# A change to a kernel

A Trainium2 kernel in raw Bass. Each change is traced through the code before it is run; then its result is given, and at the end why.

## The inputs

From the reference program:

~~~python
kernel_name = 'mk_xattn_seq_d1_seqx_r8_5d478d'
_drawn_inputs = setup_inputs
def setup_inputs(seed: int=0):
    np.random.seed(seed)
    _w = jnp.asarray
    def _rec_inputs():
        import jax
        import jax.numpy as jnp
        _rk = jax.random.key(seed)
        x = -0.0002928 + 1 * jax.random.normal(jax.random.fold_in(_rk, 1), (1, 1024, 128), jnp.float32)
        _lenS = 1024 - jax.random.randint(jax.random.fold_in(_rk, 7), (1,), 0, max(1, 1024 // 4) + 1, jnp.int32)
        _lenS2 = 6404 - jax.random.randint(jax.random.fold_in(_rk, 8), (1,), 0, max(1, 6404 // 4) + 1, jnp.int32)
        _ctx_1024P = jax.random.normal(jax.random.fold_in(_rk, 11), (1, 16, 128), jnp.float32)
        _ctx_1024c = jax.random.dirichlet(jax.random.fold_in(_rk, 511), 0.3 * jnp.ones((16,), jnp.float32), (1, 6404))
        _ctx_1024t = jnp.einsum('bsk,bkd->bsd', _ctx_1024c, _ctx_1024P)
        _ctx_1024t = _ctx_1024t * jax.lax.rsqrt(jnp.mean(jnp.square(_ctx_1024t)) + 1e-12) * 0.953939
        ctx_1024 = -1.39393e-06 + 0.999914 * (_ctx_1024t + 0.3 * jax.random.normal(jax.random.fold_in(_rk, 611), (1, 6404, 128), jnp.float32))
        return (x, ctx_1024)
    x, ctx_1024 = _rec_inputs()
    def _L0_xattn_setup():
        import jax, jax.numpy as jnp
        import numpy as np
        N_HEADS, D_MODEL, D_K, D_V = (16, 128, 64, 64)
        B, S = (2, 256)
        key = jax.random.key(seed)
        k = jax.random.split(key, 7)
        s = 1.0 / np.sqrt(D_MODEL)
        return {'input_Q': jax.random.normal(k[0], (B, S, D_MODEL), jnp.float32), 'input_K': jax.random.normal(k[1], (B, S, D_MODEL), jnp.float32), 'input_V': jax.random.normal(k[2], (B, S, D_MODEL), jnp.float32), 'W_Q': jax.random.normal(k[3], (D_MODEL, N_HEADS * D_K), jnp.float32) * s, 'W_K': jax.random.normal(k[4], (D_MODEL, N_HEADS * D_K), jnp.float32) * s, 'W_V': jax.random.normal(k[5], (D_MODEL, N_HEADS * D_V), jnp.float32) * s, 'W_O': jax.random.normal(k[6], (N_HEADS * D_V, D_MODEL), jnp.float32) * s}
    _L0_xattn_all = _L0_xattn_setup()
    _L0_xattn_in = {k: v for k, v in _L0_xattn_all.items() if k in ('W_Q', 'W_K', 'W_V', 'W_O')}
    del _L0_xattn_all
    return {'x': x, 'ctx_1024': ctx_1024, 'L0_xattn_W_Q': _L0_xattn_in['W_Q'], 'L0_xattn_W_K': _L0_xattn_in['W_K'], 'L0_xattn_W_V': _L0_xattn_in['W_V'], 'L0_xattn_W_O': _L0_xattn_in['W_O']}
def setup_inputs(seed=0):
    import zlib
    import numpy as np
    out = dict(_drawn_inputs(seed))
    spreads = {}
    factors = {}
    for name, (base, spread) in spreads.items():
        noise = np.random.default_rng([zlib.crc32(name.encode()), seed]).standard_normal(out[name].shape)
        drawn = base * np.exp(spread * noise) if base else spread * noise
        out[name] = jnp.asarray(drawn.astype(out[name].dtype))
    for name, factor in factors.items():
        out[name] = (out[name] * factor).astype(out[name].dtype)
    return out
~~~

## The kernel

This version passes the check below.

~~~python
import concourse.bass as bass
from concourse import mybir
from contextlib import ExitStack
F32 = mybir.dt.float32
I32 = mybir.dt.int32
ALU = mybir.AluOpType
ACT = mybir.ActivationFunctionType
AX = mybir.AxisListType
def cross_attention_kernel(nc: bass.Bass, xT: bass.AP, x: bass.AP, ctxT: bass.AP, w_q: bass.AP,
                           w_k: bass.AP, w_v: bass.AP, w_o: bass.AP, out: bass.AP):
    D, NQ = xT.shape
    NK = ctxT.shape[1]
    HD = w_q.shape[1]
    DH = 64
    PAIRS = HD // (2 * DH)
    SCALE = float(DH) ** -0.5
    P = 128
    QH = 512
    NQH = NQ // QH
    QT = NQ // P
    PASSES = PAIRS * NQH
    CHUNKS = -(-NK // P)
    LAST_KEYS = NK - (CHUNKS - 1) * P
    UNITS = PASSES * CHUNKS
    BLOCK = 4
    BK = BLOCK * P
    FULL_BLOCKS = NK // BK
    TAIL_KEYS = NK - FULL_BLOCKS * BK
    TAIL_CHUNKS = CHUNKS - FULL_BLOCKS * BLOCK
    TAIL_COLS = TAIL_CHUNKS * P
    BLOCKS = FULL_BLOCKS + 1
    KEY_COLS = CHUNKS * P
    TAIL_AT = FULL_BLOCKS * BK
    AHEAD = 2
    RING = 4
    EPS = 1e-5
    WARM_UP = 2
    SUM_MOST, SUM_LEAST = 1e20, 1e-20
    INV_PIECES = 2
    INV_STEPS = (3, 5)
    LIMIT_STEPS = (7, 9)
    assert NQH == 2 and BLOCKS == 13 and TAIL_CHUNKS == 3 and QT == 8
    def work_at(t, c):
        pair, h = t // 2, t % 2
        if c == 0 and t > 0:
            return ("d", t - 1, 0)
        if h == 0:
            if t == 0 and c in (0, 1, 7):
                return {0: ("k", 0, 1), 1: ("v", 0, 1), 7: ("q", 0, 1)}[c]
            if c % 4 == 2 and (c + 6) // 4 < BLOCKS:
                return ("k", pair, (c + 6) // 4)
            if c % 4 == 0 and c >= 4 and (c + 4) // 4 < BLOCKS:
                return ("v", pair, (c + 4) // 4)
        elif pair + 1 < PAIRS and c in (34, 36, 38, 40, 42, 44):
            n = (c - 34) // 2
            return (("q", "q", "k", "v", "k", "v")[n], pair + 1, (0, 1, 0, 0, 1, 1)[n])
        return None
    FIRST = [("k", 0, 0), ("q", 0, 0), ("v", 0, 0)]
    COUNT = {}
    for found in FIRST + [work_at(t, c) for t in range(PASSES) for c in range(CHUNKS)] + [("d", PASSES - 1, 0)]:
        if found is not None:
            COUNT[found] = len(COUNT) + 1
    ctx = ExitStack()
    with ctx:
        def sb(name, shape, dt=F32):
            return ctx.enter_context(nc.sbuf_tensor(name, shape, dt))
        def pb(name, shape):
            return ctx.enter_context(nc.psum_tensor(name, shape, F32))
        def sem(name):
            return ctx.enter_context(nc.semaphore(name))
        xT_sb = sb("xT_sb", [P, NQ])
        x_sb = sb("x_sb", [P, QT, D])
        wo_sb = sb("wo_sb", [P, PAIRS, D])
        wq_sb = sb("wq_sb", [P, HD])
        wk_sb = sb("wk_sb", [P, HD])
        wv_sb = sb("wv_sb", [P, HD])
        ctx_all = sb("ctx_all", [P, KEY_COLS])
        k_all = sb("k_all", [P, KEY_COLS])
        v_all = sb("v_all", [P, CHUNKS, 2 * DH])
        q_sb = sb("q_sb", [P, 2, NQ])
        probs = sb("probs", [P, RING, 2 * QH])
        sums = sb("sums", [P, 2, 2 * QH])
        o_a = sb("o_a", [P, QH])
        o_b = sb("o_b", [P, QH])
        inv_sum = sb("inv_sum", [P, QH])
        limits = sb("limits", [P, 2, PASSES])
        attn = sb("attn", [P, PAIRS, NQ])
        y = sb("y", [P, QT, D])
        stats = sb("stats", [P, QT, 6])
        mean_var = sb("mean_var", [P, QT, 2])
        inv_var = sb("inv_var", [P, QT])
        rstd = sb("rstd", [P, QT])
        ones = sb("ones", [P, DH])
        extremes = sb("extremes", [P, 2])
        in_range = sb("in_range", [P, 2])
        exact = sb("exact", [P, 1])
        use_general = sb("use_general", [1, 1], I32)
        g_row = k_all[:, 0:KEY_COLS]
        g_w = sb("g_w", [P, 3, 2 * DH])
        g_q = sb("g_q", [P, P])
        g_k = sb("g_k", [P, BK])
        g_v = sb("g_v", [P, 2 * DH])
        g_p = sb("g_p", [P, P])
        g_pT = sb("g_pT", [P, P])
        g_acc = sb("g_acc", [P, P])
        g_max = sb("g_max", [P, 1])
        g_bias = sb("g_bias", [P, 1])
        g_sum = sb("g_sum", [P, 1])
        g_inv = sb("g_inv", [P, 1])
        identity = sb("identity", [P, P])
        s_ps = pb("s_ps", [P, 2, 2 * QH])
        o_ps = pb("o_ps", [P, 2, QH])
        w_ps = pb("w_ps", [P, 2, QH])
        kq_ps, v_ps = w_ps[:, 0, :], w_ps[:, 1, :]
        y_ps = [s_ps[:, 0, 0:D], s_ps[:, 0, QH:QH + D], s_ps[:, 1, 0:D], s_ps[:, 1, QH:QH + D],
                o_ps[:, 0, 0:D], o_ps[:, 1, 0:D], w_ps[:, 0, 0:D], w_ps[:, 1, 0:D]]
        x_loaded = [sem(f"x_loaded{i}") for i in range(NQH)]
        xres_loaded = sem("xres_loaded")
        ctx_loaded = [sem(f"ctx_loaded{i}") for i in range(BLOCKS)]
        first_w_loaded = {kind: sem(f"first_w{kind}_loaded") for kind in "kqv"}
        rest_w_loaded = sem("rest_w_loaded")
        zeros_ready = sem("zeros_ready")
        consts_ready = sem("consts_ready")
        work_done = sem("work_done")
        work_half = sem("work_half")
        work_ready = sem("work_ready")
        scores_ready = sem("scores_ready")
        probs_ready = sem("probs_ready")
        sums_done = sem("sums_done")
        pv_done = sem("pv_done")
        o_a_ready = sem("o_a_ready")
        o_b_ready = sem("o_b_ready")
        o_added = sem("o_added")
        inv_ready = sem("inv_ready")
        limits_done = sem("limits_done")
        norm_done = sem("norm_done")
        last_norm_done = sem("last_norm_done")
        y_done = sem("y_done")
        y_taken = sem("y_taken")
        ln_step = sem("ln_step")
        table_loaded = sem("table_loaded")
        inv_var_ready = sem("inv_var_ready")
        rstd_ready = sem("rstd_ready")
        ln_done = sem("ln_done")
        stored = sem("stored")
        identity_ready = sem("identity_ready")
        range_step = sem("range_step")
        exact_ready = sem("exact_ready")
        exact_counted = sem("exact_counted")
        choice_ready = sem("choice_ready")
        g_w_loaded = sem("g_w_loaded")
        g_ctx_loaded = sem("g_ctx_loaded")
        g_q_done = sem("g_q_done")
        g_q_ready = sem("g_q_ready")
        g_k_done = sem("g_k_done")
        g_k_ready = sem("g_k_ready")
        g_s_done = sem("g_s_done")
        g_taken = sem("g_taken")
        g_row_step = sem("g_row_step")
        g_exp_done = sem("g_exp_done")
        g_p_ready = sem("g_p_ready")
        g_vp_done = sem("g_vp_done")
        g_vp_ready = sem("g_vp_ready")
        g_pv_done = sem("g_pv_done")
        g_attn_done = sem("g_attn_done")
        def part(n):
            return slice(n * DH, (n + 1) * DH)
        def cols_in(b):
            return TAIL_COLS if b == FULL_BLOCKS else BK
        def banks_of(found):
            if found == FIRST[1]:
                return [o_ps[:, 0, :], o_ps[:, 1, :]]
            if found == FIRST[2]:
                return [s_ps[:, 1, 0:QH], s_ps[:, 1, QH:2 * QH]]
            return [w_ps[:, 0, :], w_ps[:, 1, :]]
        def target_of(found):
            kind, at, b = found
            if kind == "k":
                return k_all[:, b * BK:b * BK + cols_in(b)], cols_in(b)
            if kind == "v":
                n = cols_in(b) // P
                return v_all[:, b * BLOCK:b * BLOCK + n, :].rearrange("p n d -> p (n d)"), cols_in(b)
            if kind == "q":
                return q_sb[:, at % 2, b * QH:(b + 1) * QH], QH
            return inv_sum[:, :], QH
        G_CHUNKS_TAIL = TAIL_CHUNKS
        TAIL_SLOT = FULL_BLOCKS
        G_BLOCKS = BLOCKS
        G_TAKES = G_BLOCKS + CHUNKS
        def g_loops(eng, per_pair, per_tile, per_head):
            with eng.Fori(0, PAIRS) as pair:
                per_pair(pair)
                with eng.Fori(0, QT) as t:
                    per_tile(pair, t)
                    for head in range(2):
                        per_head(pair, t, head, 2 * QT * pair + 2 * t + head)
        def g_blocks(eng, body):
            with eng.Fori(0, FULL_BLOCKS) as b:
                body(b, 0)
            body(FULL_BLOCKS, TAIL_SLOT)
        def g_nothing(*_):
            pass
        def if_general(eng, program):
            eng.wait_ge(choice_ready, 1)
            chosen = eng.value_load(use_general[0:1, 0:1], min_val=0, max_val=1)
            with eng.If(chosen > 0):
                program()
        block = ctx.enter_context(nc.Block())
        @block.sync
        def _(sp):
            def load_ctx(b):
                n = TAIL_KEYS if b == FULL_BLOCKS else BK
                sp.dma_start(ctx_all[:, b * BK:b * BK + n], ctxT[:, b * BK:b * BK + n]).then_inc(ctx_loaded[b], 16)
            sp.dma_start(wk_sb[:, 0:2 * DH], w_k[:, 0:2 * DH]).then_inc(first_w_loaded["k"], 16)
            load_ctx(0)
            sp.dma_start(wv_sb[:, 0:2 * DH], w_v[:, 0:2 * DH]).then_inc(first_w_loaded["v"], 16)
            for b in range(1, BLOCKS):
                load_ctx(b)
            for w_sb, w in ((wq_sb, w_q), (wk_sb, w_k), (wv_sb, w_v)):
                sp.dma_start(w_sb[:, 2 * DH:HD], w[:, 2 * DH:HD]).then_inc(rest_w_loaded, 16)
            sp.dma_start(x_sb[:, :, :], x.rearrange("(t p) d -> p t d", p=P)).then_inc(xres_loaded, 16)
            sp.dma_start(wo_sb[:, :, :], w_o.rearrange("(t p) d -> p t d", p=P)).then_inc(xres_loaded, 16)
            def general():
                def load_weights(pair):
                    sp.wait_ge(g_taken, G_TAKES * 2 * QT * pair + 1)
                    for n, w in enumerate((w_q, w_k, w_v)):
                        sp.dma_start(g_w[:, n, :], w[:, bass.ds(pair * 2 * DH, 2 * DH)]).then_inc(g_w_loaded, 16)
                def load_blocks(pair, t, head, n):
                    for taken, step in ((0, 1), (G_BLOCKS, BLOCK)):
                        with sp.Fori(0, FULL_BLOCKS) as b:
                            sp.wait_ge(g_taken, G_TAKES * n + b * step + taken + 1)
                            sp.dma_start(ctx_all[:, 0:BK], ctxT[:, bass.ds(b * BK, BK)]).then_inc(g_ctx_loaded, 16)
                g_loops(sp, load_weights, g_nothing, load_blocks)
            def store(turn):
                for n in range(QT // 2):
                    sp.wait_ge(ln_done, QT * turn + 2 * n + 2)
                    sp.dma_start(out_t[:, 2 * n:2 * n + 2, :], y[:, 2 * n:2 * n + 2, :]).then_inc(stored, 16)
            def general_and_store():
                general()
                store(1)
                sp.wait_ge(stored, 2 * 16 * (QT // 2))
            out_t = out.rearrange("(t p) d -> p t d", p=P)
            store(0)
            sp.wait_ge(stored, 16 * (QT // 2))
            if_general(sp, general_and_store)
        @block.gpsimd
        def _(pool):
            nc.gpsimd.memset(ctx_all[:, NK:KEY_COLS], 0.0).then_inc(consts_ready, 1)
            nc.gpsimd.memset(ones[:, :], 1.0).then_inc(consts_ready, 1)
            nc.gpsimd.memset(identity[:, :], 0.0).then_inc(identity_ready, 1)
            pool.wait_ge(identity_ready, 1)
            nc.gpsimd.affine_select(out=identity[:, :], in_=identity[:, :], compare_op=ALU.not_equal, fill=1.0,
                                    base=0, pattern=[[-1, P]], channel_multiplier=1).then_inc(identity_ready, 1)
            for t in range(PASSES - 1):
                pair, h = t // 2, t % 2
                pool.wait_ge(o_a_ready, t + 1)
                pool.wait_ge(o_b_ready, t + 1)
                nc.gpsimd.tensor_tensor(out=o_b[:, :], in0=o_a[:, :], in1=o_b[:, :], op=ALU.add).then_inc(o_added, 1)
                pool.wait_ge(o_added, t + 1)
                pool.wait_ge(inv_ready, INV_PIECES * (t + 1))
                nc.gpsimd.tensor_tensor(out=attn[:, pair, h * QH:(h + 1) * QH], in0=o_b[:, :], in1=inv_sum[:, :],
                                        op=ALU.mult).then_inc(norm_done, 1)
        @block.tensor
        def _(pe):
            def scores(u):
                t, c = u // CHUNKS, u % CHUNKS
                pair, h = t // 2, t % 2
                if u >= 2:
                    pe.wait_ge(probs_ready, u - 1)
                if u == 0:
                    pe.wait_ge(work_ready, COUNT["q", 0, 0])
                if u == 1:
                    pe.wait_ge(work_ready, COUNT["v", 0, 0])
                if c == 0 and u > 0:
                    pe.wait_ge(work_ready, COUNT["q", pair, h])
                if c % BLOCK == 0 and h == 0:
                    pe.wait_ge(work_ready, COUNT["k", pair, c // BLOCK])
                for half in range(2):
                    for head in range(2):
                        last = nc.tensor.matmul(s_ps[part(half), u % 2, head * QH:(head + 1) * QH],
                                                k_all[part(head), c * P + half * DH:c * P + (half + 1) * DH],
                                                q_sb[part(head), pair % 2, h * QH:(h + 1) * QH], start=True, stop=True)
                last.then_inc(scores_ready, 1)
            def product(u):
                t, c = u // CHUNKS, u % CHUNKS
                if c == 0 and t > 0:
                    pe.wait_ge(o_a_ready, t)
                    pe.wait_ge(o_b_ready, t)
                if c % BLOCK == 0 and t % 2 == 0:
                    pe.wait_ge(work_ready, COUNT["v", t // 2, c // BLOCK])
                pe.wait_ge(probs_ready, u + 1)
                for rows in range(2):
                    for head in range(2):
                        last = nc.tensor.matmul(o_ps[part(head), rows, :], v_all[part(rows), c, part(head)],
                                                probs[part(rows), u % RING, head * QH:(head + 1) * QH],
                                                start=(c == 0), stop=(c == CHUNKS - 1))
                last.then_inc(pv_done, 1)
            def work(found):
                kind, at, b = found
                banks = banks_of(found)
                if found not in FIRST:
                    pe.wait_ge(work_ready, COUNT[found] - 1)
                if kind in "kqv":
                    if at == 0:
                        pe.wait_ge(first_w_loaded[kind], 16)
                    else:
                        pe.wait_ge(rest_w_loaded, 48)
                if kind in "kv" and at == 0:
                    pe.wait_ge(ctx_loaded[b], 16)
                    if b == FULL_BLOCKS:
                        pe.wait_ge(consts_ready, 2)
                if kind == "q" and at == 0:
                    pe.wait_ge(x_loaded[b], 16)
                if kind == "d":
                    pe.wait_ge(sums_done, CHUNKS * (at + 1))
                if kind == "v":
                    for m in range(cols_in(b) // P):
                        for rows in range(2):
                            for half in range(2):
                                at_key = b * BK + m * P + half * DH
                                last = nc.tensor.matmul(banks[rows][part(half), m * P:(m + 1) * P],
                                                        ctx_all[part(rows), at_key:at_key + DH],
                                                        wv_sb[part(rows), at * P:(at + 1) * P], start=True, stop=True)
                    last.then_inc(work_done, 1)
                    return
                for rows in range(2):
                    for head in range(2):
                        if kind == "k":
                            weights = wk_sb[part(rows), at * P + head * DH:at * P + (head + 1) * DH]
                            moving = ctx_all[part(rows), b * BK:b * BK + cols_in(b)]
                        elif kind == "q":
                            weights = wq_sb[part(rows), at * P + head * DH:at * P + (head + 1) * DH]
                            moving = xT_sb[part(rows), b * QH:(b + 1) * QH]
                        else:
                            weights = ones[part(rows), :]
                            moving = sums[part(rows), at % 2, head * QH:(head + 1) * QH]
                        n = target_of(found)[1]
                        last = nc.tensor.matmul(banks[rows][part(head), 0:n], weights, moving, start=True, stop=True)
                last.then_inc(work_done, 1)
            pe.wait_ge(consts_ready, 2)
            pe.wait_ge(zeros_ready, 1)
            for _ in range(WARM_UP):
                nc.tensor.matmul(s_ps[0:DH, 0, 0:QH], ones[:, :], o_a[:, :], start=True, stop=True)
            for found in FIRST:
                work(found)
            for u in range(AHEAD):
                scores(u)
            for u in range(UNITS):
                if u + AHEAD < UNITS:
                    scores(u + AHEAD)
                found = work_at(u // CHUNKS, u % CHUNKS)
                if found is not None:
                    work(found)
                product(u)
            work(("d", PASSES - 1, 0))
            def project_output(t, pairs):
                for pair in pairs:
                    last = nc.tensor.matmul(y_ps[t], attn[:, pair, t * P:(t + 1) * P], wo_sb[:, pair, :],
                                            start=(pair == 0), stop=(pair == PAIRS - 1))
                return last
            pe.wait_ge(xres_loaded, 32)
            pe.wait_ge(norm_done, PASSES - 1)
            pe.wait_ge(probs_ready, UNITS)
            for t in range(QT // 2):
                project_output(t, range(PAIRS)).then_inc(y_done, 1)
            pe.wait_ge(o_added, PASSES)
            for t in (4, 5):
                project_output(t, range(PAIRS - 1))
            pe.wait_ge(work_ready, COUNT["d", PASSES - 1, 0])
            for t in (6, 7):
                project_output(t, range(PAIRS - 1))
            pe.wait_ge(last_norm_done, 1)
            for t in range(QT // 2, QT):
                project_output(t, [PAIRS - 1]).then_inc(y_done, 1)
            pe.wait_ge(y_taken, QT)
            pe.wait_ge(exact_ready, 1)
            nc.tensor.matmul(s_ps[0:1, 0, 0:1], exact[:, :], ones[:, 0:1], start=True, stop=True).then_inc(exact_counted, 1)
            def general():
                pe.wait_ge(identity_ready, 2)
                def queries(pair, t):
                    pe.wait_ge(g_w_loaded, 48 * pair + 48)
                    pe.wait_ge(g_taken, G_TAKES * 2 * QT * pair + G_TAKES * 2 * t + 1)
                    nc.tensor.matmul(kq_ps[:, 0:P], g_w[:, 0, :], xT_sb[:, bass.ds(t * P, P)],
                                     start=True, stop=True).then_inc(g_q_done, 1)
                def head_of_tile(pair, t, head, n):
                    rows = slice(head * DH, (head + 1) * DH)
                    def block_scores(b, slot):
                        if slot != TAIL_SLOT:
                            pe.wait_ge(g_ctx_loaded, n * (32 * FULL_BLOCKS) + b * 16 + 16)
                        pe.wait_ge(g_q_ready, QT * pair + t + 1)
                        pe.wait_ge(g_taken, G_TAKES * n + b + 1)
                        cols, at = (TAIL_COLS, TAIL_AT) if slot == TAIL_SLOT else (BK, 0)
                        nc.tensor.matmul(kq_ps[:, 0:cols], g_w[:, 1, :], ctx_all[:, at:at + cols],
                                         start=True, stop=True).then_inc(g_k_done, 1)
                        pe.wait_ge(g_k_ready, G_BLOCKS * n + b + 1)
                        nc.tensor.matmul(s_ps[:, 0, 0:cols], g_q[rows, :], g_k[rows, 0:cols],
                                         start=True, stop=True).then_inc(g_s_done, 1)
                    g_blocks(pe, block_scores)
                    def block_product(b, slot):
                        if slot != TAIL_SLOT:
                            pe.wait_ge(g_ctx_loaded, n * (32 * FULL_BLOCKS) + b * 16 + (16 * FULL_BLOCKS + 16))
                        for m in range(G_CHUNKS_TAIL if slot == TAIL_SLOT else BLOCK):
                            k = CHUNKS * n + BLOCK * b + m
                            pe.wait_ge(g_p_ready, k + 1)
                            cols = (TAIL_AT if slot == TAIL_SLOT else 0) + m * P
                            nc.tensor.matmul(v_ps[:, 0:2 * DH], ctx_all[:, cols:cols + P], g_w[:, 2, :],
                                             start=True, stop=True)
                            nc.tensor.transpose(kq_ps[:, 0:P], g_p[:, :], identity[:, :]).then_inc(g_vp_done, 1)
                            pe.wait_ge(g_vp_ready, k + 1)
                            nc.tensor.matmul(o_ps[rows, 0, 0:P], g_v[:, rows], g_pT[:, :],
                                             start=True, stop=True).then_inc(g_pv_done, 1)
                    g_blocks(pe, block_product)
                g_loops(pe, g_nothing, queries, head_of_tile)
                pe.wait_ge(g_attn_done, 2 * QT * PAIRS)
                for t in range(QT):
                    project_output(t, range(PAIRS)).then_inc(y_done, 1)
            if_general(pe, general)
        @block.scalar
        def _(act):
            def exps(u):
                if u >= RING:
                    act.wait_ge(pv_done, u - RING + 1)
                    act.wait_ge(sums_done, u - RING + 1)
                act.wait_ge(scores_ready, u + 1)
                nc.scalar.activation(probs[:, u % RING, :], s_ps[:, u % 2, :], ACT.Exp, scale=SCALE).then_inc(probs_ready, 1)
            def take_half(found):
                target, n = target_of(found)
                if found[0] == "d" and found[1] > 0:
                    act.wait_ge(norm_done, found[1])
                    act.wait_ge(limits_done, 2 * found[1])
                act.wait_ge(work_done, COUNT[found])
                nc.scalar.activation(target, banks_of(found)[0][:, 0:n], ACT.Copy).then_inc(work_half, 1)
            act.dma_start(wq_sb[:, 0:2 * DH], w_q[:, 0:2 * DH]).then_inc(first_w_loaded["q"], 16)
            for h in range(NQH):
                act.dma_start(xT_sb[:, h * QH:(h + 1) * QH], xT[:, h * QH:(h + 1) * QH]).then_inc(x_loaded[h], 16)
            for found in FIRST:
                take_half(found)
            for u in range(AHEAD):
                exps(u)
            for u in range(UNITS):
                t, c = u // CHUNKS, u % CHUNKS
                if u + AHEAD < UNITS:
                    exps(u + AHEAD)
                found = work_at(t, c)
                if found is not None:
                    take_half(found)
                if c == CHUNKS - 1:
                    act.wait_ge(pv_done, u + 1)
                    if t > 0:
                        act.wait_ge(norm_done, t)
                    nc.scalar.activation(o_a[:, :], o_ps[:, 0, :], ACT.Copy).then_inc(o_a_ready, 1)
            take_half(("d", PASSES - 1, 0))
            def general():
                def head_of_tile(pair, t, head, n):
                    def copy_k(b, slot):
                        cols = TAIL_COLS if slot == TAIL_SLOT else BK
                        act.wait_ge(g_k_done, G_BLOCKS * n + b + 1)
                        nc.scalar.activation(g_k[:, 0:cols], kq_ps[:, 0:cols], ACT.Copy).then_inc(g_k_ready, 1)
                    g_blocks(act, copy_k)
                    act.wait_ge(g_row_step, 5 * n + 2)
                    nc.scalar.activation(g_row[:, 0:NK], g_row[:, 0:NK], ACT.Exp, bias=g_bias[:, 0:1], scale=SCALE,
                                         accum_out=g_sum[:, 0:1]).then_inc(g_exp_done, 1)
                    def copy_vp(b, slot):
                        for m in range(G_CHUNKS_TAIL if slot == TAIL_SLOT else BLOCK):
                            act.wait_ge(g_vp_done, CHUNKS * n + BLOCK * b + m + 1)
                            nc.scalar.activation(g_v[:, :], v_ps[:, 0:2 * DH], ACT.Copy)
                            nc.scalar.activation(g_pT[:, :], kq_ps[:, 0:P], ACT.Copy).then_inc(g_vp_ready, 1)
                    g_blocks(act, copy_vp)
                g_loops(act, g_nothing, g_nothing, head_of_tile)
            def roots(turn):
                for n in range(QT // 2):
                    act.wait_ge(inv_var_ready, QT // 2 * turn + n + 1)
                    ts = slice(2 * n, 2 * n + 2)
                    nc.scalar.activation(rstd[:, ts], inv_var[:, ts], ACT.Sqrt).then_inc(rstd_ready, 1)
            def general_and_roots():
                general()
                roots(1)
            act.wait_ge(consts_ready, 2)
            nc.scalar.activation(rstd[:, 0:1], ones[:, 0:1], ACT.Sqrt).then_inc(table_loaded, 1)
            act.wait_ge(table_loaded, 1)
            roots(0)
            if_general(act, general_and_roots)
        @block.vector
        def _(dve):
            nc.vector.memset(o_a[:, :], 0.0).then_inc(zeros_ready, 1)
            def add_half(found):
                target, n = target_of(found)
                dve.wait_ge(work_half, COUNT[found])
                nc.vector.tensor_tensor(out=target, in0=target, in1=banks_of(found)[1][:, 0:n],
                                        op=ALU.add).then_inc(work_ready, 1)
            def add_sums(u):
                t, c = u // CHUNKS, u % CHUNKS
                rows = LAST_KEYS if c == CHUNKS - 1 else P
                dve.wait_ge(probs_ready, u + 1)
                if c == 0:
                    nc.vector.tensor_copy(sums[:, t % 2, :], probs[:, u % RING, :]).then_inc(sums_done, 1)
                else:
                    dve.wait_ge(sums_done, u)
                    nc.vector.tensor_tensor(out=sums[0:rows, t % 2, :], in0=sums[0:rows, t % 2, :],
                                            in1=probs[0:rows, u % RING, :], op=ALU.add).then_inc(sums_done, 1)
            def invert_sums(t, n):
                w = QH // INV_PIECES
                dve.wait_ge(work_ready, COUNT["d", t, 0])
                nc.vector.reciprocal(inv_sum[:, n * w:(n + 1) * w], inv_sum[:, n * w:(n + 1) * w]).then_inc(inv_ready, 1)
            def find_limit(t, n):
                dve.wait_ge(inv_ready, INV_PIECES * (t + 1))
                nc.vector.tensor_reduce(out=limits[:, n, t:t + 1], in_=inv_sum[:, :], axis=AX.X,
                                        op=(ALU.add, ALU.min)[n]).then_inc(limits_done, 1)
            for found in FIRST:
                add_half(found)
            for u in range(AHEAD):
                add_sums(u)
            for u in range(UNITS):
                t, c = u // CHUNKS, u % CHUNKS
                if c == CHUNKS - 1 and t < PASSES - 1:
                    dve.wait_ge(pv_done, u + 1)
                    if t > 0:
                        dve.wait_ge(norm_done, t)
                    nc.vector.tensor_copy(o_b[:, :], o_ps[:, 1, :]).then_inc(o_b_ready, 1)
                if u + AHEAD < UNITS:
                    add_sums(u + AHEAD)
                found = work_at(t, c)
                if found is not None:
                    add_half(found)
                if t > 0 and c in INV_STEPS:
                    invert_sums(t - 1, INV_STEPS.index(c))
                if t > 0 and c in LIMIT_STEPS:
                    find_limit(t - 1, LIMIT_STEPS.index(c))
            last = PASSES - 1
            dve.wait_ge(o_a_ready, PASSES)
            dve.wait_ge(pv_done, UNITS)
            nc.vector.tensor_tensor(out=o_a[:, :], in0=o_a[:, :], in1=o_ps[:, 1, :], op=ALU.add).then_inc(o_added, 1)
            add_half(("d", last, 0))
            for n in range(INV_PIECES):
                invert_sums(last, n)
            dve.wait_ge(o_added, PASSES)
            dve.wait_ge(inv_ready, INV_PIECES * PASSES)
            nc.vector.tensor_tensor(out=attn[:, PAIRS - 1, QH:NQ], in0=o_a[:, :], in1=inv_sum[:, :],
                                    op=ALU.mult).then_inc(last_norm_done, 1)
            def layer_norm(turn):
                STEPS = 5
                for n in range(QT // 2):
                    before = STEPS * (QT // 2 * turn + n)
                    tiles = (2 * n, 2 * n + 1)
                    for t in tiles:
                        dve.wait_ge(y_done, QT * turn + t + 1)
                        nc.vector.tensor_tensor(out=y[:, t, :], in0=y_ps[t], in1=x_sb[:, t, :],
                                                op=ALU.add).then_inc(y_taken, 1)
                    for t in tiles:
                        dve.wait_ge(y_taken, QT * turn + t + 1)
                        nc.vector.bn_stats(stats[:, t, :], y[:, t, :]).then_inc(ln_step, 1)
                    for m, t in enumerate(tiles):
                        dve.wait_ge(ln_step, before + m + 1)
                        nc.vector.bn_aggr(mean_var[:, t, :], stats[:, t, :]).then_inc(ln_step, 1)
                    dve.wait_ge(ln_step, before + 4)
                    ts = slice(2 * n, 2 * n + 2)
                    nc.vector.tensor_scalar(out=inv_var[:, ts], in0=mean_var[:, ts, 1], scalar1=EPS, scalar2=None,
                                            op0=ALU.add).then_inc(ln_step, 1)
                    dve.wait_ge(ln_step, before + 5)
                    nc.vector.reciprocal(inv_var[:, ts], inv_var[:, ts]).then_inc(inv_var_ready, 1)
                    dve.wait_ge(rstd_ready, QT // 2 * turn + n + 1)
                    for t in tiles:
                        nc.vector.tensor_scalar(out=y[:, t, :], in0=y[:, t, :], scalar1=mean_var[:, t, 0:1],
                                                scalar2=rstd[:, t:t + 1], op0=ALU.subtract,
                                                op1=ALU.mult).then_inc(ln_done, 1)
            dve.wait_ge(xres_loaded, 32)
            layer_norm(0)
            for n in range(2):
                find_limit(last, n)
            dve.wait_ge(limits_done, 2 * PASSES)
            for n, extreme in enumerate((ALU.add, ALU.min)):
                nc.vector.tensor_reduce(out=extremes[:, n:n + 1], in_=limits[:, n, :], axis=AX.X,
                                        op=extreme).then_inc(range_step, 1)
            dve.wait_ge(range_step, 2)
            for n, (bound, within) in enumerate(((1 / SUM_LEAST, ALU.is_lt), (1 / SUM_MOST, ALU.is_ge))):
                nc.vector.tensor_scalar(out=in_range[:, n:n + 1], in0=extremes[:, n:n + 1], scalar1=bound, scalar2=None,
                                        op0=within).then_inc(range_step, 1)
            dve.wait_ge(range_step, 4)
            nc.vector.tensor_tensor(out=exact[:, :], in0=in_range[:, 0:1], in1=in_range[:, 1:2],
                                    op=ALU.mult).then_inc(exact_ready, 1)
            dve.wait_ge(exact_counted, 1)
            nc.vector.tensor_scalar(out=use_general[:, :], in0=s_ps[0:1, 0, 0:1], scalar1=P - 0.5, scalar2=None,
                                    op0=ALU.is_lt).then_inc(choice_ready, 1)
            def general():
                dve.wait_ge(norm_done, PASSES - 1)
                dve.sem_inc(g_taken, 1)
                nc.vector.memset(g_row[:, NK:KEY_COLS], 0.0)
                def queries(pair, t):
                    dve.wait_ge(g_q_done, QT * pair + t + 1)
                    nc.vector.tensor_copy(g_q[:, :], kq_ps[:, 0:P]).then_inc(g_q_ready, 1)
                def head_of_tile(pair, t, head, n):
                    rows = slice(head * DH, (head + 1) * DH)
                    def take_scores(b, slot):
                        cols = TAIL_KEYS if slot == TAIL_SLOT else BK
                        dve.wait_ge(g_s_done, G_BLOCKS * n + b + 1)
                        nc.vector.tensor_copy(g_row[:, bass.ds(b * BK, cols)], s_ps[:, 0, 0:cols]).then_inc(g_taken, 1)
                    g_blocks(dve, take_scores)
                    dve.wait_ge(g_taken, G_TAKES * n + (G_BLOCKS + 1))
                    nc.vector.tensor_reduce(out=g_max[:, :], in_=g_row[:, 0:NK], axis=AX.X,
                                            op=ALU.max).then_inc(g_row_step, 1)
                    dve.wait_ge(g_row_step, 5 * n + 1)
                    nc.vector.tensor_scalar(out=g_bias[:, :], in0=g_max[:, :], scalar1=-SCALE, scalar2=None,
                                            op0=ALU.mult).then_inc(g_row_step, 1)
                    dve.wait_ge(g_exp_done, n + 1)
                    nc.vector.reciprocal(g_inv[:, :], g_sum[:, :]).then_inc(g_row_step, 1)
                    dve.wait_ge(g_row_step, 5 * n + 3)
                    nc.vector.tensor_scalar(out=g_row[:, 0:NK], in0=g_row[:, 0:NK], scalar1=g_inv[:, 0:1], scalar2=None,
                                            op0=ALU.mult).then_inc(g_row_step, 1)
                    dve.wait_ge(g_row_step, 5 * n + 4)
                    nc.vector.memset(g_acc[rows, :], 0.0).then_inc(g_row_step, 1)
                    def take_products(b, slot):
                        for m in range(G_CHUNKS_TAIL if slot == TAIL_SLOT else BLOCK):
                            nc.vector.tensor_copy(g_p[:, :], g_row[:, bass.ds(b * BK + m * P, P)]).then_inc(g_p_ready, 1)
                            dve.wait_ge(g_row_step, 5 * n + 5)
                            dve.wait_ge(g_pv_done, CHUNKS * n + BLOCK * b + m + 1)
                            dve.wait_ge(g_taken, G_TAKES * n + BLOCK * b + (G_BLOCKS + m + 1))
                            nc.vector.tensor_tensor(out=g_acc[rows, :], in0=g_acc[rows, :], in1=o_ps[rows, 0, 0:P],
                                                    op=ALU.add).then_inc(g_taken, 1)
                    g_blocks(dve, take_products)
                    dve.wait_ge(g_taken, G_TAKES * n + (G_TAKES + 1))
                    nc.vector.tensor_copy(attn[rows, bass.ds(pair, 1), bass.ds(t * P, P)].rearrange("p a q -> p (a q)"),
                                          g_acc[rows, :]).then_inc(g_attn_done, 1)
                g_loops(dve, g_nothing, queries, head_of_tile)
            def general_and_norm():
                general()
                dve.wait_ge(stored, 16 * (QT // 2))
                layer_norm(1)
            if_general(dve, general_and_norm)
def kernel(**inputs):
    import numpy as np
    import concourse.bacc as bacc
    from concourse import mybir as mb
    from concourse.bass_utils import run_bass_kernel_spmd
    x = np.asarray(inputs["x"])[0]
    context = np.asarray(inputs["ctx_1024"])[0]
    arrays = {
        "in_xT": np.ascontiguousarray(x.T),
        "in_x": np.ascontiguousarray(x),
        "in_ctxT": np.ascontiguousarray(context.T),
        "in_wq": np.ascontiguousarray(inputs["L0_xattn_W_Q"]),
        "in_wk": np.ascontiguousarray(inputs["L0_xattn_W_K"]),
        "in_wv": np.ascontiguousarray(inputs["L0_xattn_W_V"]),
        "in_wo": np.ascontiguousarray(inputs["L0_xattn_W_O"]),
    }
    nc = bacc.Bacc("TRN2", target_bir_lowering=False, num_devices=1)
    args = [nc.dram_tensor(n, a.shape, mb.dt.from_np(a.dtype), kind="ExternalInput").ap() for n, a in arrays.items()]
    out = nc.dram_tensor("out_0", x.shape, mb.dt.from_np(x.dtype), kind="ExternalOutput").ap()
    cross_attention_kernel(nc, *args, out)
    r = run_bass_kernel_spmd(nc, [arrays], core_ids=[0])
    return r.results[0]["out_0"].reshape(1, *x.shape)
~~~

## The check

Each version is built for the chip and then run in the instruction-level simulator with its race detector on. The run must end, and the outputs must be finite and agree with the reference within bounds. A version can fail by a data race, a semaphore race, a deadlock, NaN or inf, wrong values, a read of memory that it has not written, or a refusal by the build. The simulator fills memory that was never written with NaN and refuses most reads of bytes that still belong to an earlier tile. The race detector takes semaphore waits and drains, with what follows from them, as order. Queue order serves between TensorE's matmuls and transposes, except in the row-tile case below; on another engine it does not order a compute instruction's write after an earlier compute instruction's read, whatever the distance. It also counts as data races, when nothing orders them, two engines on one PSUM bank and 32-partition quadrant, reads included; two matmuls from different row tiles of one tiling mode into one bank and quadrant; and two Pool instructions in which different Q7 cores both read or both write the same 16 partitions, the cores being counted from each operand's start partition. A wait on an engine's compute instruction covers its earlier compute instructions. Most reads of SBUF or PSUM bytes last written under another tensor's name are refused, padding included.

## Change 1, to the kernel above

~~~diff
--- before.py
+++ after.py
@@ -34,7 +34,7 @@
     AHEAD = 2
     RING = 4
     EPS = 1e-5
-    WARM_UP = 2
+    WARM_UP = 3
     SUM_MOST, SUM_LEAST = 1e20, 1e-20
     INV_PIECES = 2
     INV_STEPS = (3, 5)
@@ -55,7 +55,8 @@
             n = (c - 34) // 2
             return (("q", "q", "k", "v", "k", "v")[n], pair + 1, (0, 1, 0, 0, 1, 1)[n])
         return None
-    FIRST = [("k", 0, 0), ("q", 0, 0), ("v", 0, 0)]
+    FIRST = [("a", 0, 0), ("q", 0, 0), ("k", 0, 0), ("v", 0, 0)]
+    WHOLE = FIRST[:2]
     COUNT = {}
     for found in FIRST + [work_at(t, c) for t in range(PASSES) for c in range(CHUNKS)] + [("d", PASSES - 1, 0)]:
         if found is not None:
@@ -116,6 +117,7 @@
                 o_ps[:, 0, 0:D], o_ps[:, 1, 0:D], w_ps[:, 0, 0:D], w_ps[:, 1, 0:D]]
         x_loaded = [sem(f"x_loaded{i}") for i in range(NQH)]
         xres_loaded = sem("xres_loaded")
+        chunk_loaded = sem("chunk_loaded")
         ctx_loaded = [sem(f"ctx_loaded{i}") for i in range(BLOCKS)]
         first_w_loaded = {kind: sem(f"first_w{kind}_loaded") for kind in "kqv"}
         rest_w_loaded = sem("rest_w_loaded")
@@ -168,15 +170,26 @@
         def cols_in(b):
             return TAIL_COLS if b == FULL_BLOCKS else BK
         def banks_of(found):
-            if found == FIRST[1]:
+            if found == FIRST[0]:
+                return [s_ps[:, 1, 0:QH], s_ps[:, 1, 0:QH]]
+            if found in (FIRST[1], FIRST[3]):
                 return [o_ps[:, 0, :], o_ps[:, 1, :]]
-            if found == FIRST[2]:
-                return [s_ps[:, 1, 0:QH], s_ps[:, 1, QH:2 * QH]]
             return [w_ps[:, 0, :], w_ps[:, 1, :]]
+        def first_key(found):
+            return P if found == FIRST[2] else 0
+        def pieces_of(found):
+            one, two = banks_of(found)
+            if found == FIRST[0]:
+                return one[part(0), 0:P], k_all[part(0), 0:P], two[part(1), 0:P], k_all[part(1), 0:P]
+            w = QH // 2
+            return one[:, 0:w], q_sb[:, 0, 0:w], two[:, 0:w], q_sb[:, 0, w:QH]
         def target_of(found):
             kind, at, b = found
+            if kind == "a":
+                return k_all[:, 0:P], P
             if kind == "k":
-                return k_all[:, b * BK:b * BK + cols_in(b)], cols_in(b)
+                skip = first_key(found)
+                return k_all[:, b * BK + skip:b * BK + cols_in(b)], cols_in(b) - skip
             if kind == "v":
                 n = cols_in(b) // P
                 return v_all[:, b * BLOCK:b * BLOCK + n, :].rearrange("p n d -> p (n d)"), cols_in(b)
@@ -212,7 +225,8 @@
                 n = TAIL_KEYS if b == FULL_BLOCKS else BK
                 sp.dma_start(ctx_all[:, b * BK:b * BK + n], ctxT[:, b * BK:b * BK + n]).then_inc(ctx_loaded[b], 16)
             sp.dma_start(wk_sb[:, 0:2 * DH], w_k[:, 0:2 * DH]).then_inc(first_w_loaded["k"], 16)
-            load_ctx(0)
+            sp.dma_start(ctx_all[:, 0:P], ctxT[:, 0:P]).then_inc(chunk_loaded, 16)
+            sp.dma_start(ctx_all[:, P:BK], ctxT[:, P:BK]).then_inc(ctx_loaded[0], 16)
             sp.dma_start(wv_sb[:, 0:2 * DH], w_v[:, 0:2 * DH]).then_inc(first_w_loaded["v"], 16)
             for b in range(1, BLOCKS):
                 load_ctx(b)
@@ -269,11 +283,12 @@
                     pe.wait_ge(probs_ready, u - 1)
                 if u == 0:
                     pe.wait_ge(work_ready, COUNT["q", 0, 0])
-                if u == 1:
-                    pe.wait_ge(work_ready, COUNT["v", 0, 0])
+                    pe.wait_ge(work_half, COUNT["q", 0, 0])
                 if c == 0 and u > 0:
                     pe.wait_ge(work_ready, COUNT["q", pair, h])
-                if c % BLOCK == 0 and h == 0:
+                if u == 1:
+                    pe.wait_ge(work_ready, COUNT["k", 0, 0])
+                if u > 0 and c % BLOCK == 0 and h == 0:
                     pe.wait_ge(work_ready, COUNT["k", pair, c // BLOCK])
                 for half in range(2):
                     for head in range(2):
@@ -298,6 +313,23 @@
             def work(found):
                 kind, at, b = found
                 banks = banks_of(found)
+                if kind == "a":
+                    pe.wait_ge(first_w_loaded["k"], 16)
+                    pe.wait_ge(chunk_loaded, 16)
+                    nc.tensor.matmul(banks[0][:, 0:P], wk_sb[:, 0:P], ctx_all[:, 0:P],
+                                     start=True, stop=True).then_inc(work_done, 1)
+                    return
+                if found in WHOLE:
+                    pe.wait_ge(first_w_loaded["q"], 16)
+                    pe.wait_ge(x_loaded[0], 16)
+                    for n in range(2):
+                        last = nc.tensor.matmul(banks[n][:, 0:QH // 2], wq_sb[:, 0:P],
+                                                xT_sb[:, n * (QH // 2):(n + 1) * (QH // 2)], start=True, stop=True)
+                    last.then_inc(work_done, 1)
+                    return
+                if found == FIRST[3]:
+                    pe.wait_ge(work_half, COUNT["q", 0, 0])
+                    pe.wait_ge(work_ready, COUNT["q", 0, 0])
                 if found not in FIRST:
                     pe.wait_ge(work_ready, COUNT[found] - 1)
                 if kind in "kqv":
@@ -327,7 +359,7 @@
                     for head in range(2):
                         if kind == "k":
                             weights = wk_sb[part(rows), at * P + head * DH:at * P + (head + 1) * DH]
-                            moving = ctx_all[part(rows), b * BK:b * BK + cols_in(b)]
+                            moving = ctx_all[part(rows), b * BK + first_key(found):b * BK + cols_in(b)]
                         elif kind == "q":
                             weights = wq_sb[part(rows), at * P + head * DH:at * P + (head + 1) * DH]
                             moving = xT_sb[part(rows), b * QH:(b + 1) * QH]
@@ -340,11 +372,12 @@
             pe.wait_ge(consts_ready, 2)
             pe.wait_ge(zeros_ready, 1)
             for _ in range(WARM_UP):
-                nc.tensor.matmul(s_ps[0:DH, 0, 0:QH], ones[:, :], o_a[:, :], start=True, stop=True)
-            for found in FIRST:
+                nc.tensor.matmul(s_ps[0:DH, 0, 0:QH // 2], ones[:, :], o_a[:, 0:QH // 2], start=True, stop=True)
+            for found in FIRST[:3]:
                 work(found)
-            for u in range(AHEAD):
-                scores(u)
+            scores(0)
+            work(FIRST[3])
+            scores(1)
             for u in range(UNITS):
                 if u + AHEAD < UNITS:
                     scores(u + AHEAD)
@@ -429,14 +462,18 @@
                     act.wait_ge(norm_done, found[1])
                     act.wait_ge(limits_done, 2 * found[1])
                 act.wait_ge(work_done, COUNT[found])
-                nc.scalar.activation(target, banks_of(found)[0][:, 0:n], ACT.Copy).then_inc(work_half, 1)
+                mine = banks_of(found)[0][:, 0:n]
+                if found in WHOLE:
+                    mine, target, _, _ = pieces_of(found)
+                nc.scalar.activation(target, mine, ACT.Copy).then_inc(work_half, 1)
             act.dma_start(wq_sb[:, 0:2 * DH], w_q[:, 0:2 * DH]).then_inc(first_w_loaded["q"], 16)
             for h in range(NQH):
                 act.dma_start(xT_sb[:, h * QH:(h + 1) * QH], xT[:, h * QH:(h + 1) * QH]).then_inc(x_loaded[h], 16)
-            for found in FIRST:
+            for found in FIRST[:3]:
                 take_half(found)
-            for u in range(AHEAD):
-                exps(u)
+            exps(0)
+            take_half(FIRST[3])
+            exps(1)
             for u in range(UNITS):
                 t, c = u // CHUNKS, u % CHUNKS
                 if u + AHEAD < UNITS:
@@ -485,6 +522,11 @@
             nc.vector.memset(o_a[:, :], 0.0).then_inc(zeros_ready, 1)
             def add_half(found):
                 target, n = target_of(found)
+                if found in WHOLE:
+                    _, _, mine, target = pieces_of(found)
+                    dve.wait_ge(work_done, COUNT[found])
+                    nc.vector.tensor_copy(target, mine).then_inc(work_ready, 1)
+                    return
                 dve.wait_ge(work_half, COUNT[found])
                 nc.vector.tensor_tensor(out=target, in0=target, in1=banks_of(found)[1][:, 0:n],
                                         op=ALU.add).then_inc(work_ready, 1)
~~~

### Trace

1. Hunks in order.
- `WARM_UP` 2→3.
- `FIRST` becomes a, q, k, v. `COUNT`: a=1, q00=2, k00=3, v00=4; later items shift by one.
- New semaphore `chunk_loaded`.
- `banks_of`: "a" uses `s_ps[:, 1, 0:QH]`; q00 and v00 both use `o_ps`; k00 uses `w_ps`. New `first_key`, `pieces_of`; `target_of` for k00 is `k_all[:, 128:512]`, 384 columns.
- The ctx block 0 load is split: 0:128 on `chunk_loaded`, 128:512 on `ctx_loaded[0]`.
- `scores`: u=0 waits `work_ready` 2 and `work_half` 2; u=1 waits `work_ready` 3; the v00 wait is removed.
- `work`: full-array matmuls for "a" and q00; v00 waits for both q00 copies; k00 moving operand starts at 128.
- PE order: warm-up on 256 columns, a, q, k, scores(0), v, scores(1).
- ACT order: take a, q, k, exps(0), take v, exps(1).
- DVE `add_half` for `WHOLE` copies from PSUM after `work_done`.

2. Banks. `s_ps` is 2×1024 fp32 = 4 banks: slot 0 is banks 0,1; slot 1 is banks 2,3. `o_ps` is banks 4,5; `w_ps` banks 6,7. The warm-up writes bank 0, partitions 0:64, reading `o_a[:, 0:256]`, zeroed before `zeros_ready`. The operands are a subset of written bytes.

3. Work "a". The matmul is `wk_sb[:, 0:128]` [128,128] against `ctx_all[:, 0:128]`, out bank 2 columns 0:128, after `first_w_loaded["k"]` 16 and `chunk_loaded` 16. Output partitions 0:64 are head 0, 64:128 head 1, the layout `scores` reads by `k_all[part(head), ...]`. ACT copies `one[part(0), 0:P]` and DVE `two[part(1), 0:P]`, both after `work_done` 1. Do the two engines collide in bank 2? ACT reads quadrants 0,1, DVE quadrants 2,3. The Trainium skill, "PSUM — Partial Sum Buffer", states that different quadrants of one bank may be accessed at the same time. The SBUF targets are disjoint partitions, and each copy keeps its source partitions.

4. Work q00. Two matmuls [128,128]×[128,256] write bank 4 and bank 5, columns 0:256, after `first_w_loaded["q"]` and `x_loaded[0]` (xT columns 0:512). ACT copies bank 4 to `q_sb[:, 0, 0:256]`, DVE copies bank 5 to `q_sb[:, 0, 256:512]`, each after `work_done` 2. Separate banks, separate columns; together they fill 0:512.

5. Work k00. Four 64×64-tile matmuls, 384 columns, row tile 0 into bank 6, row tile 1 into bank 7, after `ctx_loaded[0]`, which covers exactly columns 128:512. ACT copies bank 6 after `work_done` 3; DVE adds bank 7 after `work_half` 3. `k_all` 0:128 from "a" plus 128:512 covers block 0. For pair 1, `("k",1,0)` differs from `FIRST[2]`, so skip is 0 and 512 columns are written.

6. scores(0). It reads `k_all[:, 0:128]` and `q_sb[:, 0, 0:512]`. `work_half` 2 is ACT's a and q copies; `work_ready` 2 is DVE's a and q copies. Each semaphore has one incrementing engine, in `COUNT` order, so each value has one meaning. It writes banks 0,1 with row tile = head. Is row tile 1 or 0 colliding with the warm-up in bank 0? The warm-up is K=128, M=64, another tiling mode, and it precedes the q00 matmul whose `work_done` lies behind `work_half` 2. Head 0 goes to bank 0, head 1 to bank 1, so the row tiles have their own banks.

7. Work v00. It overwrites banks 4,5 columns 0:512. The q00 readers are covered by `pe.wait_ge(work_half, COUNT["q", 0, 0])` and the matching `work_ready` wait. It reads `ctx_all` 0:512: 128:512 by `ctx_loaded[0]`; 0:128 by the `chunk_loaded` wait PE made in "a". `wv_sb` by `first_w_loaded["v"]`. `rows` picks both bank and row tile. ACT copies bank 4 to `v_all[:, 0:4, :]` after `work_done` 4; DVE adds bank 5 after `work_half` 4.

8. scores(1) and the removed wait. The old wait on v00 protected banks 2,3, which v00 no longer uses. Bank 2's readers are now the "a" copies: ACT's under `work_half` 2, DVE's under `work_ready` 2, both waited in scores(0). It reads `k_all[:, 128:256]`, final after `work_ready` 3, which it waits for. Chunks 2,3 follow in PE order; u=4 waits `COUNT["k",0,1]`=5. At u=51 (t=1, h=1) only the q wait applies; u=102 (pair 1, c=0) satisfies `u > 0` and waits for k(1,0).

9. Loop trip u=0 on PE: scores(2) waits `probs_ready` 1. Then `work(("k",0,1))`, count 5, waits `work_ready` 4: DVE's v00 add, which covers its k00 add from bank 7 and, through `work_half` 4, ACT's k00 copy from bank 6. Then product(0) writes banks 4,5 with `start=True`. Have the v00 readers finished? `c % BLOCK == 0 and t % 2 == 0` gives `work_ready` ≥ `COUNT["v",0,0]`=4, which follows DVE's read of bank 5 and ACT's read of bank 4. Row tiles: v00's row r wrote bank 4+r and product's row r writes the same bank. The `start=True` matmuls for head 0 and head 1 hit different quadrants, so neither clears the other's bits; stale bits from v00 are cleared at c=0.

10. Deadlock. ACT: take a (`work_done` 1), q (2), k (3), exps(0) needs `scores_ready` 1. scores(0) needs `work_half` 2 and `work_ready` 2, both depending only on `work_done` ≤ 2. take v needs `work_done` 4; work v needs only values 2. exps(1) needs scores(1), needing `work_ready` 3: DVE's k add needs `work_half` 3, issued before exps(0). DVE: a, q, k, then v add (`work_half` 4, given after exps(0)), then add_sums(0), (1) on `probs_ready` 1, 2. exps(0..3) have no `sums_done` wait. exps(2) needs scores(2), on `probs_ready` 1. take k01 needs `work_done` 5, which needs `work_ready` 4, already reachable. No cycle forms.

11. Same-engine neighbours. ACT's a, q, k copies and exps(0) touch disjoint SBUF. DVE's copies to `k_all[64:128, 0:128]` and `q_sb` are disjoint from its `o_a` memset and from the k add on 128:512. exps(0) reads banks 0,1 while PE writes 4,5 and then 2,3; exps(1) reads 2,3 after `scores_ready` 2. DVE's "a" read of bank 2 can overlap PE's q00 writes only in banks 4,5.

12. Operands and totals. GpSimd gains nothing; new PSUM reads are fp32 on ACT and DVE, one PSUM input each. The ctx DMA slices have 512 B and 1536 B rows. The last `("d",15,0)` waits use `COUNT`, and every item still increments `work_done`, `work_half`, `work_ready` once each. The general path's `ctx_all[:, 0:BK]` reload comes after `choice_ready`, behind both new DMAs' waits. Values: K=128 contraction in one matmul equals the sum of two halves up to rounding.

13. Weighing. No unordered pair, cycle or unwritten read was found. The riskiest new access is the simultaneous ACT and DVE read of bank 2, kept apart by `part(0)` versus `part(1)`; next is the reuse of `o_ps` for v00, closed by the two waits under `found == FIRST[3]` and by product(0)'s `work_ready` 4. The version should pass.

Verdict before the run: it passes the check (chance of passing: 88 in 100).

### Result

The version passed the check. It also gave the right result on a Trainium2 chip.

## Why change 1 passed

A near version failed with a data race:

~~~text
PsumBankConflict: PSUM bank conflict (core 0): Activation READ(o_ps) and the earlier DVE READ(o_ps) both use PSUM bank 5, partitions 0-31, and nothing orders them: the earlier instruction is DVE instruction #2 and engine Activation is only synchronized with DVE instructions through #1.
Prior Instruction I-15935 : DVE TensorCopy wait:S[work_done]>=1 out=[dt.float32@k_all_set+64:[[6528, 128], [1, 64]]] in=[dt.float32@o_ps_set+576:[[1024, 128], [1, 64]]]  update:S[work_ready]++1
[cut]
~~~

From that version to this one:

~~~diff
--- before.py
+++ after.py
@@ -172,12 +172,16 @@
         def banks_of(found):
             if found == FIRST[0]:
-                return [o_ps[:, 1, :]]
-            if found == FIRST[1]:
-                return [o_ps[:, 0, :]]
-            if found == FIRST[3]:
+                return [s_ps[:, 1, 0:QH], s_ps[:, 1, 0:QH]]
+            if found in (FIRST[1], FIRST[3]):
                 return [o_ps[:, 0, :], o_ps[:, 1, :]]
             return [w_ps[:, 0, :], w_ps[:, 1, :]]
         def first_key(found):
             return P if found == FIRST[2] else 0
+        def pieces_of(found):
+            one, two = banks_of(found)
+            if found == FIRST[0]:
+                return one[part(0), 0:P], k_all[part(0), 0:P], two[part(1), 0:P], k_all[part(1), 0:P]
+            w = QH // 2
+            return one[:, 0:w], q_sb[:, 0, 0:w], two[:, 0:w], q_sb[:, 0, w:QH]
         def target_of(found):
             kind, at, b = found
@@ -319,6 +323,8 @@
                     pe.wait_ge(first_w_loaded["q"], 16)
                     pe.wait_ge(x_loaded[0], 16)
-                    nc.tensor.matmul(banks[0][:, :], wq_sb[:, 0:P], xT_sb[:, 0:QH],
-                                     start=True, stop=True).then_inc(work_done, 1)
+                    for n in range(2):
+                        last = nc.tensor.matmul(banks[n][:, 0:QH // 2], wq_sb[:, 0:P],
+                                                xT_sb[:, n * (QH // 2):(n + 1) * (QH // 2)], start=True, stop=True)
+                    last.then_inc(work_done, 1)
                     return
                 if found == FIRST[3]:
@@ -457,8 +463,8 @@
                     act.wait_ge(limits_done, 2 * found[1])
                 act.wait_ge(work_done, COUNT[found])
+                mine = banks_of(found)[0][:, 0:n]
                 if found in WHOLE:
-                    n = n // 2
-                    target = target[:, 0:n]
-                nc.scalar.activation(target, banks_of(found)[0][:, 0:n], ACT.Copy).then_inc(work_half, 1)
+                    mine, target, _, _ = pieces_of(found)
+                nc.scalar.activation(target, mine, ACT.Copy).then_inc(work_half, 1)
             act.dma_start(wq_sb[:, 0:2 * DH], w_q[:, 0:2 * DH]).then_inc(first_w_loaded["q"], 16)
             for h in range(NQH):
@@ -518,6 +524,7 @@
                 target, n = target_of(found)
                 if found in WHOLE:
+                    _, _, mine, target = pieces_of(found)
                     dve.wait_ge(work_done, COUNT[found])
-                    nc.vector.tensor_copy(target[:, n // 2:n], banks_of(found)[0][:, n // 2:n]).then_inc(work_ready, 1)
+                    nc.vector.tensor_copy(target, mine).then_inc(work_ready, 1)
                     return
                 dve.wait_ge(work_half, COUNT[found])
~~~

The weak place is the `WHOLE` path. ACT and DVE each wait only on `work_done`, so both can read PSUM at once with nothing ordering them. The rule, from the check and the Trainium skill, "PSUM — Partial Sum Buffer": two engines on one bank and 32-partition quadrant collide, reads and disjoint columns included; other quadrants or banks are clean.

`pieces_of` keeps to it. For "a", ACT reads `one[part(0), 0:P]` and DVE `two[part(1), 0:P]`: one bank, partitions 0:64 against 64:128. For q00, two matmuls write `banks[n][:, 0:QH // 2]`, one bank per reader.

The near version put "a" in `o_ps[:, 1, :]` and split it by columns. The message's DVE copy, with `work_done` ≥ 1, reads `o_ps_set+576` (512 + 64), 64 columns over 128 partitions: that is `banks_of(found)[0][:, n // 2:n]` with n = 128. The ACT read is likely its copy of columns 0:64 of that bank 5. ACT was ordered only behind DVE #1, likely the `o_a` memset through `zeros_ready`. The near version's q00 had the same column split in `o_ps[:, 0, :]`; that conflict follows from the code and is not in the printed message.

In the original kernel `dve.wait_ge(work_half, COUNT[found])` and a second bank kept the readers apart; non-`WHOLE` items retain both.

The trace in hindsight. Step 3 decided it, separating the two readers of bank 2 by quadrant; step 4 did so by bank for q00, and steps 7 and 9 closed the reuse of `o_ps`. The message's "bank 5" for `o_ps[:, 1, :]` agrees with step 2's numbering.

One false clause, step 8: at u=51 "only the q wait applies". `if u >= 2` also gives `pe.wait_ge(probs_ready, u - 1)`, value 50. The conclusion stands.

No step rested on left-out lines or a guess. The run settles that the race detector accepts both engines on different quadrants of one bank; the chip run separately gave the right result.

To carry over. When the evacuation of one matmul result is split between ScalarE and VectorE with no wait between them, check that the two reads fall in different PSUM banks or different 32-partition quadrants; a split by columns within one bank collides.
